# A change to a kernel

A Trainium2 kernel in raw Bass. Each change is traced through the code before it is run; then its result is given, and at the end why.

## The inputs

From the reference program:

~~~python
kernel_name = 'mk_macaron_d1_jaxref_r8_57b42b'
~~~

The reference program's inputs, by name, type and shape:

~~~text
L0_attn_x: float32 [32, 256, 128]
L0_attn_W_qk: float32 [128, 256]
L0_attn_b_qk: float32 [256]
L0_attn_W_v: float32 [128, 256]
L0_attn_b_v: float32 [256]
L0_attn_W_g: float32 [128, 256]
L0_attn_b_g: float32 [256]
L0_attn_W_o: float32 [256, 128]
L0_attn_b_o: float32 [128]
L0_ffn_Wfc_s: float32 [128, 512]
L0_ffn_bfc_s: float32 [512]
L0_ffn_Wproj_s: float32 [512, 128]
L0_ffn_bproj_s: float32 [128]
L0_ffn_Wr: float32 [128, 8]
L0_ffn_Wfc: float32 [8, 128, 512]
L0_ffn_bfc: float32 [8, 512]
L0_ffn_Wproj: float32 [8, 512, 128]
L0_ffn_bproj: float32 [8, 128]
~~~

## The kernel

This version passes the check below. Parts that the changes do not touch are left out, as marked.

~~~python
from contextlib import ExitStack
import numpy as np
import concourse.bass as bass
from concourse import mybir
F32 = mybir.dt.float32
F32R = mybir.dt.float32r
U32 = mybir.dt.uint32
I32 = mybir.dt.int32
ALU = mybir.AluOpType
ACT = mybir.ActivationFunctionType
AX = mybir.AxisListType
ds = bass.ds
P = 128
SEQ = 256
HEADS, KD, VD = 16, 8, 16
VB = HEADS * VD
HID = 512
NE = 8
EX = NE + 1
JOB = 512
SUB = JOB // P
CH = HID // P
TOKENS = 32 * SEQ
MOST = TOKENS // JOB
HALF_JOBS = MOST + NE - 1
JOBS = 2 * HALF_JOBS
LN_EPS = 1e-5
RMS_EPS = float(np.finfo(np.float32).eps)
DENOM_LO, DENOM_HI = 1.0, 50000.0
UP_RING, G_RING = 3, 16
PAIRS = HEADS // 2
QT = 4
S_RING, M_RING, A_RING, F_RING = 2, 3, 3, 2
ROUTE = 15
CAUSAL = 3 * P
C_ID, C_BEFORE, C_IOTA = 0, P, 2 * P
C_QLOW, C_KLOW = C_IOTA + NE, C_IOTA + NE + 1
C_LOWER = C_KLOW + 1
C_FULL = C_LOWER + NE * NE
C_JOB = C_FULL + MOST
C_SAME = C_JOB + HALF_JOBS
C_END = C_SAME + 2 * P
def ffn_phase(nc, m, name, load, store):
    tiles = m["tokens"] // JOB
    blocks = m["tokens"] // P
    all_jobs = tiles + JOBS
    middle = tiles + HALF_JOBS
    ctx = ExitStack()
    with ctx:
        def sb(n, shape, dt=F32):
            return ctx.enter_context(nc.sbuf_tensor(f"{name}_{n}", shape, dt))
        def pb(n, cols=512):
            return ctx.enter_context(nc.psum_tensor(f"{name}_{n}", [P, cols], F32))
        def sem(n):
            return ctx.enter_context(nc.semaphore(f"{name}_{n}"))
        x, w_hi, w_lo, const = m["x"], m["w_hi"], m["w_lo"], m["const"]
        ident, before = const[:, C_ID:C_ID + P], const[:, C_BEFORE:C_BEFORE + P]
        same_half = const[:, C_SAME:C_SAME + P]
        wr, biases = sb("wr", [P, NE]), sb("biases", [P, EX, CH + 1])
# ... lines 60 to 65 left out
        carrier = sb("carrier", [P, 1])
# ... lines 67 to 69 left out
        number, total = sb("number", [P, blocks]), sb("total", [P, 2 * NE])
        logits = sb("logits", [P, blocks, NE])
        chosen = sb("chosen", [P, NE, 2 * blocks])
        counts = sb("counts", [P, NE])
        ones = sb("ones", [P, P])
        passed = sb("passed", [P, 2 * NE, MOST])
        jobs_of, start, end, start_slot = (sb(n, [P, 2 * NE]) for n in ("jobs_of", "start", "end", "start_slot"))
        pairs = sb("pairs", [P, 2, NE, NE])
        ended, expert = sb("ended", [P, 2, HALF_JOBS, NE]), sb("expert", [P, JOBS])
        table = sb("table", [P, JOBS], I32)
        slot_f = sb("slot_f", [P, 2 * blocks])
        slot = sb("slot", [P, 2 * blocks], U32)
        xj = xf[1][:].rearrange("p (j c) -> p j c", j=SUB)
        x_hi, x_lo = sb("x_hi", [P, JOB], F32R), sb("x_lo", [P, JOB], F32R)
        h = [sb(f"h{i}", [P, 2 * JOB]) for i in range(4)]
        h_hi = [sb(f"h_hi{i}", [P, 2 * JOB], F32R) for i in range(2)]
        h_lo = [sb(f"h_lo{i}", [P, 2 * JOB], F32R) for i in range(2)]
        w_up = [sb(f"w_up{i}", [P, 2, HID], F32R) for i in range(2)]
        w_down = sb("w_down", [P, 2, HID], F32R)
        equal, key = (h[1][:, i * JOB:(i + 1) * JOB].rearrange("p (n e) -> p n e", e=NE) for i in range(2))
        counts_wide, slot_part = (h[i][:].rearrange("p (e c) -> p e c", e=NE) for i in range(2))
        bias_up, bias_down = [sb(f"bias_up{i}", [P, CH]) for i in range(2)], sb("bias_down", [P, 1])
        y_sb, y_rows = xf[0], sb("y_rows", [P, SUB, P])
        gathered_at = [h[i // 8][:, (i % 8) * P:(i % 8 + 1) * P] for i in range(G_RING)]
        stage = [h[i][:] for i in range(4)]
# ... lines 95 to 104 left out
        route, gap_done, egap_done, gate_step = sem("route"), sem("gap_done"), sem("egap_done"), sem("gate_step")
        counted, placed, totalled = sem("counted"), sem("placed"), sem("totalled")
        table_done, slots_done = sem("table_done"), sem("slots_done")
        x_loaded, x_turned, x_hi_done, x_lo_done = sem("x_loaded"), sem("x_turned"), sem("x_hi_done"), sem("x_lo_done")
        up_ready, down_ready = sem("up_ready"), sem("down_ready")
        up_done, gelu_done, hi_done, lo_done = sem("up_done"), sem("gelu_done"), sem("hi_done"), sem("lo_done")
        down_half, y_taken, y_turned = sem("down_half"), sem("y_taken"), sem("y_turned")
        rows_done, y_stored, x_updated = sem("rows_done"), sem("y_stored"), sem("x_updated")
# ... lines 113 to 117 left out
        STATS = 2 * SUB
        block = ctx.enter_context(nc.Block())
        def first(t):
            return isinstance(t, int) and t == 0
        def rows_of(dram, t, half):
            return dram[half][:, ds(SUB * t - SUB * (tiles + half * HALF_JOBS), SUB), :]
        @block.sync
        def _(sp):
            if load:
                sp.dma_start(x[:, 0:2 * SUB, :], m["x_dram"][:, 0:2 * SUB, :]).then_inc(loaded_x[0], 16)
                sp.dma_start(const[:], m["const_dram"]).then_inc(loaded_const, 16)
            for dst, src in ((wr[:], m["wr_dram"]), (biases[:], m["bias_dram"])):
                sp.dma_start(dst, src).then_inc(loaded_small, 16)
            if load:
                sp.dma_start(x[:, 2 * SUB:6 * SUB, :], m["x_dram"][:, 2 * SUB:6 * SUB, :]).then_inc(loaded_x[1], 16)
                for e in range(EX):
                    if e >= 4:
                        sp.wait_ge(w_lo_done, e - 3)
                    up, down = m["w_dram"][e]
                    sp.dma_start(stage[e % 4][:, 0:HID], up).then_inc(loaded_w[e], 16)
                    sp.dma_start(stage[e % 4][:, HID:].rearrange("p (c n) -> p c n", c=CH), down)\
                      .then_inc(loaded_w[e], 16)
                    if e == 1:
                        sp.dma_start(x[:, 6 * SUB:, :], m["x_dram"][:, 6 * SUB:, :]).then_inc(loaded_x[2], 16)
                sp.wait_ge(preset, 2)
                for t in range(JOBS):
                    at = SUB * (t % HALF_JOBS)
                    sp.dma_start(m["x_slots"][t // HALF_JOBS][:, at:at + SUB, :], y_rows[:]).then_inc(cleared, 16)
            def load_job(t, half=None):
                if not first(t):
                    sp.wait_ge(x_turned, t)
                src = rows_of(m["x_slots"], t, half) if half is not None else xn[:, ds(SUB * t, SUB), :]
                sp.dma_start(xj, src).then_inc(x_loaded, 16)
            sp.wait_ge(xn_done, blocks)
            sp.wait_ge(logits_done, tiles)
            load_job(0)
            with sp.Fori(1, tiles) as t:
                load_job(t)
            sp.wait_ge(scattered[0], 16 * (before_now + blocks))
            with sp.Fori(tiles, middle) as t:
                load_job(t, 0)
            sp.wait_ge(scattered[1], 16 * (before_now + blocks))
            with sp.Fori(middle, all_jobs) as t:
                load_job(t, 1)
            sp.wait_ge(y_stored, 16 * JOBS)
            if store:
                for t in range(tiles):
                    sp.wait_ge(combined, 2 * SUB * (t + 1))
                    sp.dma_start(m["out_dram"][:, SUB * t:SUB * (t + 1), :], x[:, SUB * t:SUB * (t + 1), :])\
                      .then_inc(stored, 16)
                sp.wait_ge(stored, 16 * tiles)
        @block.tensor
        def _(pe):
# ... lines 171 to 184 left out
            def place():
                pe.wait_ge(route, ROUTE)
                for e in range(NE):
                    last = pe.matmul(t_ps[:, e:e + 1], chosen[:, e, :], ones[:, 0:1], start=True, stop=True)
                last.then_inc(counted, 1)
                pe.wait_ge(route, ROUTE + 2)
                second = const[:, C_SAME + P:C_END]
                pe.matmul(b_ps[:, 0:NE], ones[:], counts[:], start=True, stop=True)
                pe.matmul(b_ps[:, NE:2 * NE], second, counts[:], start=True, stop=True).then_inc(totalled, 1)
                for e in range(NE):
                    out = r_ps[:, e * P:(e + 1) * P]
                    pe.matmul(out, before, chosen[:, e, :], start=True, stop=False)
                    last = pe.matmul(out, counts_wide[:, e, :], same_half, start=False, stop=True)
                last.then_inc(placed, 1)
# ... lines 199 to 203 left out
            def up(t, par, routed):
                pe.wait_ge(x_lo_done, t + 1)
                if routed:
                    pe.wait_ge(up_ready, t - tiles + 1)
                parts = (w_up[par][:, 0, :], w_up[par][:, 1, :]) if routed else (w_hi[:, 0, 0:HID], w_lo[:, 0, 0:HID])
                for c in range(CH):
                    q = CH * t + c
                    if c == 0 and not first(t) or c >= UP_RING:
                        pe.wait_ge(gelu_done, q if c == 0 else q - UP_RING + 1)
                    bank = up_ps[c % UP_RING]
                    hi, lo = (part[:, c * P:(c + 1) * P] for part in parts)
                    pe.matmul(bank[:], hi, x_hi[:], start=True, stop=False)
                    pe.matmul(bank[:], hi, x_lo[:], start=False, stop=False)
                    pe.matmul(bank[:], lo, x_hi[:], start=False, stop=True).then_inc(up_done, 1)
            def down(t, routed):
                if not first(t):
                    pe.wait_ge(y_taken, t)
                if routed:
                    pe.wait_ge(down_ready, t - tiles + 1)
                parts = (w_down[:, 0, :], w_down[:, 1, :]) if routed else (w_hi[:, 0, HID:], w_lo[:, 0, HID:])
                for c in range(CH):
                    if c % 2 == 0:
                        pe.wait_ge(lo_done, 2 * t + c // 2 + 1)
                    cols = slice((c % 2) * JOB, (c % 2 + 1) * JOB)
                    hi, lo = (part[:, c * P:(c + 1) * P] for part in parts)
                    a_hi, a_lo = h_hi[c // 2][:, cols], h_lo[c // 2][:, cols]
                    pe.matmul(y_ps[:], hi, a_hi, start=(c == 0), stop=False)
                    pe.matmul(y_ps[:], hi, a_lo, start=False, stop=False)
                    last = pe.matmul(y_ps[:], lo, a_hi, start=False, stop=(c == CH - 1))
                    if c % 2:
                        last.then_inc(down_half, 1)
            def back(t, routed):
                pe.wait_ge(y_taken, t + 1)
                if not routed:
                    if not first(t):
                        pe.wait_ge(x_updated, t)
                elif isinstance(t, int) and t == tiles:
                    pe.wait_ge(x_updated, tiles)
                else:
                    pe.wait_ge(rows_done, t - tiles)
                for j in range(SUB):
                    last = pe.transpose(b_ps[:, j * P:(j + 1) * P], y_sb[:, j * P:(j + 1) * P], ident)
                last.then_inc(y_turned, 1)
            def job(t, par, routed, before=None, two_before=None, more=True):
                up(t, par, routed)
                if more:
                    turn(t + 1)
                if two_before is not None:
                    back(t - 2, two_before)
                if before is not None:
                    down(t - 1, before)
            pe.wait_ge(preset, 1)
            pe.wait_ge(loaded_small, 32)
            if load:
# ... lines 258 to 279 left out
            job(all_jobs - 2, 0, True, True, True)
            job(all_jobs - 1, 1, True, True, True, more=False)
            back(all_jobs - 2, True)
            down(all_jobs - 1, True)
            back(all_jobs - 1, True)
        @block.scalar
        def _(act):
            def route_take(t):
                act.wait_ge(xn_turned, t + 1)
                if t >= 2:
                    act.wait_ge(logits_done, t - 1)
                act.activation(xf[t % 2][:], (t_ps, b_ps)[t % 2][:], ACT.Copy).then_inc(xf_done, 1)
            def split_weights(e):
                act.wait_ge(loaded_w[e], 32)
                act.activation(w_hi[:, e, :], stage[e % 4], ACT.Copy).then_inc(w_hi_done, 1)
            def take_x(t):
                act.wait_ge(x_turned, t + 1)
                if not first(t):
                    act.wait_ge(up_done, CH * t)
                act.activation(x_hi[:], t_ps[:], ACT.Copy).then_inc(x_hi_done, 1)
            def place_down(t):
                e = act.value_load(table[0:1, ds(t - tiles, 1)], min_val=1, max_val=NE)
                for i, part in enumerate((w_hi, w_lo)):
                    act.activation(w_down[:, i, :], part[:, ds(e, 1), HID:].squeeze(1), ACT.Copy)
                act.activation(bias_down[:], biases[:, ds(e, 1), CH:CH + 1].squeeze(1), ACT.Copy).then_inc(down_ready, 1)
            def hidden(t, par, routed, down_before):
                if routed:
                    act.wait_ge(up_ready, t - tiles + 1)
                bias = bias_up[par][:] if routed else biases[:, 0, 0:CH]
                for c in range(CH):
                    if c == 0 and down_before:
                        act.wait_ge(y_taken, t - 1)
                    if c % 2 == 0 and (not isinstance(t, int) or t >= 2):
                        act.wait_ge(lo_done, 2 * t - 3 + c // 2)
                    act.wait_ge(up_done, CH * t + c + 1)
                    act.activation(h[2 * par + c // 2][:, (c % 2) * JOB:(c % 2 + 1) * JOB], up_ps[c % UP_RING][:],
                                   ACT.Gelu_apprx_tanh, bias=bias[:, c:c + 1]).then_inc(gelu_done, 1)
                    if c == 1 and down_before:
                        place_down(t - 1)
            def take_y(t, routed):
                act.wait_ge(down_half, 2 * t + 2)
                if routed:
                    act.wait_ge(down_ready, t - tiles + 1)
                if not first(t):
                    act.wait_ge(y_turned, t)
                act.activation(y_sb[:], y_ps[:], ACT.Identity,
                               bias=bias_down[:] if routed else biases[:, 0, CH:CH + 1]).then_inc(y_taken, 1)
            def take_rows(t, half):
                act.wait_ge(y_turned, t + 1)
                if not isinstance(t, int) or t > tiles:
                    act.wait_ge(y_stored, 16 * (t - tiles))
                act.activation(y_rows[:].rearrange("p j c -> p (j c)"), b_ps[:], ACT.Copy).then_inc(rows_done, 1)
                act.wait_ge(rows_done, t - tiles + 1)
                act.dma_start(rows_of(m["y_slots"], t, half), y_rows[:]).then_inc(y_stored, 16)
            def job(t, par, routed, before=False, two_before=None, turn_next=True, half=0):
                if two_before is not None:
                    take_y(t - 2, two_before)
                hidden(t, par, routed, before)
                if turn_next:
                    take_x(t + 1)
                if two_before:
                    take_rows(t - 2, half)
# ... lines 342 to 347 left out
            job(0, 0, False)
            job(1, 1, False)
            with act.Fori(1, tiles // 2) as two:
                job(2 * two, 0, False, False, False)
                job(2 * two + 1, 1, False, False, False)
            act.wait_ge(table_done, 1)
            job(tiles, 0, True, False, False)
            job(tiles + 1, 1, True, True, False)
            if load:
                act.wait_ge(cleared, 16 * JOBS)
            job(tiles + 2, 0, True, True, True)
            job(tiles + 3, 1, True, True, True)
            with act.Fori(tiles // 2 + 2, middle // 2 + 1) as two:
                job(2 * two, 0, True, True, True)
                job(2 * two + 1, 1, True, True, True)
            job(middle + 1, 0, True, True, True)
            job(middle + 2, 1, True, True, True, half=1)
            with act.Fori(middle // 2 + 2, all_jobs // 2 - 1) as two:
                job(2 * two, 0, True, True, True, half=1)
                job(2 * two + 1, 1, True, True, True, half=1)
            job(all_jobs - 2, 0, True, True, True, half=1)
            job(all_jobs - 1, 1, True, True, True, turn_next=False, half=1)
            take_y(all_jobs - 2, True)
            act.wait_ge(y_taken, all_jobs - 1)
            place_down(all_jobs - 1)
            take_rows(all_jobs - 2, 1)
            take_y(all_jobs - 1, True)
            take_rows(all_jobs - 1, 1)
        @block.vector
        def _(dve):
            def route_stats(t):
                if load:
                    dve.wait_ge(loaded_x[0 if t < 2 else 1 if t < 6 else 2], 16)
                if t >= 2:
                    dve.wait_ge(rstd_done, t - 1)
# ... lines 383 to 396 left out
            def choose():
                wide = [P, blocks, NE]
                iota = const[:, C_IOTA:C_IOTA + NE].unsqueeze(1).to_broadcast(wide)
                dve.wait_ge(logits_done, tiles)
                dve.tensor_copy(logits[:].rearrange("p n e -> p (n e)"), r_ps[:, 0:blocks * NE]).then_inc(route, 1)
                for k in range(2):
                    base = 1 + 8 * k
                    one_hot = chosen[:].rearrange("p e (h k n) -> p k h n e", h=2, k=2)[:, k]
                    dve.wait_ge(route, base)
                    dve.tensor_reduce(best[k][:], logits[:], AX.X, ALU.max).then_inc(route, 1)
                    dve.wait_ge(route, base + 1)
                    dve.tensor_tensor(equal, logits[:], best[k][:].unsqueeze(2).to_broadcast(wide), ALU.is_equal)\
                       .then_inc(route, 1)
                    dve.wait_ge(route, base + 2)
                    dve.tensor_tensor(key, equal, iota, ALU.mult).then_inc(route, 1)
                    dve.wait_ge(route, base + 3)
                    dve.tensor_reduce(number[:], key, AX.X, ALU.min).then_inc(route, 1)
                    dve.wait_ge(route, base + 4)
                    for half in range(2):
                        rows = slice(half * blocks // 2, (half + 1) * blocks // 2)
                        dve.tensor_tensor(one_hot[:, half], number[:, rows].unsqueeze(2).to_broadcast([P, blocks // 2, NE]),
                                          iota[:, rows], ALU.is_equal).then_inc(route, 1)
                    if k == 0:
                        dve.wait_ge(route, base + 6)
                        for half in range(2):
                            rows = slice(half * blocks // 2, (half + 1) * blocks // 2)
                            dve.scalar_tensor_tensor(logits[:, rows], one_hot[:, half], -1e30, logits[:, rows],
                                                     ALU.mult, ALU.add).then_inc(route, 1)
                dve.tensor_tensor(gap[:], best[1][:], best[0][:], ALU.subtract).then_inc(gap_done, 1)
            def place():
                dve.wait_ge(counted, 1)
                dve.tensor_copy(counts[:], t_ps[:, 0:NE]).then_inc(route, 1)
                dve.tensor_copy(counts_wide, t_ps[:, 0:NE].unsqueeze(2).to_broadcast([P, NE, P])).then_inc(route, 1)
                dve.wait_ge(totalled, 1)
                halves = "p (h e) -> p h e"
                base = ROUTE + 2
                dve.tensor_copy(total[:], b_ps[:, 0:2 * NE]).then_inc(route, 1)
                dve.wait_ge(route, base + 1)
                dve.tensor_tensor(total[:, 0:NE], total[:, 0:NE], total[:, NE:], ALU.subtract).then_inc(route, 1)
                dve.wait_ge(route, base + 2)
                most = [P, 2 * NE, MOST]
                dve.tensor_tensor(passed[:], total[:].unsqueeze(2).to_broadcast(most),
                                  const[:, C_FULL:C_FULL + MOST].unsqueeze(1).to_broadcast(most), ALU.is_gt).then_inc(route, 1)
                dve.wait_ge(route, base + 3)
                dve.tensor_reduce(jobs_of[:], passed[:], AX.X, ALU.add).then_inc(route, 1)
                dve.wait_ge(route, base + 4)
                lower = const[:, C_LOWER:C_LOWER + NE * NE].rearrange("p (a b) -> p a b", a=NE)
                for half in range(2):
                    dve.tensor_tensor(pairs[:, half], jobs_of[:, half * NE:(half + 1) * NE].unsqueeze(1)
                                      .to_broadcast([P, NE, NE]), lower, ALU.mult).then_inc(route, 1)
                dve.wait_ge(route, base + 6)
                dve.tensor_reduce(start[:].rearrange(halves, h=2), pairs[:], AX.X, ALU.add).then_inc(route, 1)
                dve.wait_ge(route, base + 7)
                dve.tensor_tensor(end[:], start[:], jobs_of[:], ALU.add).then_inc(route, 1)
                dve.tensor_scalar(start_slot[:], start[:], float(JOB), None, ALU.mult).then_inc(route, 1)
                dve.wait_ge(route, base + 9)
                jobs = [P, HALF_JOBS, NE]
                for half in range(2):
                    dve.tensor_tensor(ended[:, half], end[:, half * NE:(half + 1) * NE].unsqueeze(1).to_broadcast(jobs),
                                      const[:, C_JOB:C_JOB + HALF_JOBS].unsqueeze(2).to_broadcast(jobs), ALU.is_le)\
                       .then_inc(route, 1)
                dve.wait_ge(route, base + 11)
                dve.tensor_reduce(expert[:].rearrange("p (h j) -> p h j", h=2), ended[:], AX.X, ALU.add).then_inc(route, 1)
                dve.wait_ge(route, base + 12)
                dve.tensor_scalar(expert[:], expert[:], float(NE - 1), 1.0, ALU.min, ALU.add).then_inc(route, 1)
                dve.wait_ge(route, base + 13)
                dve.tensor_copy(table[:], expert[:]).then_inc(table_done, 1)
                dve.wait_ge(placed, 1)
                wide = [P, NE, blocks]
                for half in range(2):
                    cols = slice(half * blocks, (half + 1) * blocks)
                    dve.tensor_tensor(slot_part[:, :, cols], r_ps[:].rearrange("p (e c) -> p e c", e=NE)[:, :, cols],
                                      start_slot[:, half * NE:(half + 1) * NE].unsqueeze(2).to_broadcast(wide), ALU.add)\
                       .then_inc(route, 1)
                dve.wait_ge(route, base + 15)
                dve.tensor_tensor(slot_part, slot_part, chosen[:], ALU.mult).then_inc(route, 1)
                dve.wait_ge(route, base + 16)
                dve.tensor_reduce(slot_f[:], slot_part.rearrange("p e c -> p c e"), AX.X, ALU.add).then_inc(route, 1)
                dve.wait_ge(route, base + 17)
                dve.tensor_copy(slot[:], slot_f[:]).then_inc(slots_done, 1)
            def split_x(t):
                dve.wait_ge(x_hi_done, t + 1)
                dve.tensor_tensor(x_lo[:], t_ps[:], x_hi[:].bitcast(F32), ALU.subtract).then_inc(x_lo_done, 1)
            def split_h(t, par, s):
                buf = h[2 * par + s]
                dve.wait_ge(gelu_done, CH * t + 2 * s + 2)
                if not first(t):
                    dve.wait_ge(down_half, 2 * t - 1 + s)
                dve.tensor_copy(h_hi[s][:], buf[:]).then_inc(hi_done, 1)
                dve.wait_ge(hi_done, 2 * t + s + 1)
                dve.tensor_tensor(h_lo[s][:], buf[:], h_hi[s][:].bitcast(F32), ALU.subtract).then_inc(lo_done, 1)
            def place_up(t, par):
                e = dve.value_load(table[0:1, ds(t - tiles, 1)], min_val=1, max_val=NE)
                dve.wait_ge(gelu_done, CH * (t - 1))
                dve.memset(carrier[:], 0.0)
                for i, part in enumerate((w_hi, w_lo)):
                    dve.tensor_copy(w_up[par][:, i, :], part[:, ds(e, 1), 0:HID].squeeze(1))
                dve.tensor_copy(bias_up[par][:], biases[:, ds(e, 1), 0:CH].squeeze(1)).then_inc(up_ready, 1)
            def update(t):
                dve.wait_ge(y_turned, t + 1)
                rows = x[:, ds(SUB * t, SUB), :].rearrange("p j c -> p (j c)")
                dve.scalar_tensor_tensor(rows, b_ps[:], 0.5, rows, ALU.mult, ALU.add).then_inc(x_updated, 1)
            def job(t, par, updates=True, turn_next=True, routed_next=True):
                if turn_next and routed_next:
                    place_up(t + 1, 1 - par)
                if turn_next:
                    split_x(t + 1)
                if updates:
                    update(t - 2)
                split_h(t, par, 0)
                split_h(t, par, 1)
            def combine(half, k):
# ... lines 509 to 514 left out
                dve.scalar_tensor_tensor(x[:, n, :], y, gate[:, choice, n:n + 1], x[:, n, :],
                                         ALU.mult, ALU.add).then_inc(combined, 1)
            dve.memset(half_neg[:], -0.5)
            dve.memset(eps[:], LN_EPS)
# ... lines 519 to 532 left out
            choose()
            place()
            split_x(0)
            job(0, 0, updates=False, routed_next=False)
            job(1, 1, updates=False, routed_next=False)
            with dve.Fori(1, tiles // 2 - 1) as two:
                job(2 * two, 0, routed_next=False)
                job(2 * two + 1, 1, routed_next=False)
            job(tiles - 2, 0, routed_next=False)
            dve.wait_ge(table_done, 1)
            for t in range(tiles - 1, tiles + 2):
                job(t, t % 2)
            with dve.Fori(tiles // 2 + 1, all_jobs // 2 - 1) as two:
# ... lines 546 to 549 left out
            dve.wait_ge(egap_done, 1)
            dve.tensor_scalar(egap1[:], egap[:], 2.0, 2.0, ALU.mult, ALU.add).then_inc(gate_step, 1)
            dve.wait_ge(gate_step, 1)
            dve.reciprocal(gate[:, 0, :], egap1[:]).then_inc(gate_step, 1)
# ... lines 554 to 562 left out
        def _(pool):
            pool.wait_ge(preset, 1)
            for t in range(tiles):
                pool.wait_ge(stats_step, STATS * (t + 1))
                if t:
                    pool.wait_ge(rstd_done, t)
                pool.tensor_tensor(veps[:], mv[t % 2][:, :, 1], eps[:], ALU.add).then_inc(var_eps, 1)
                pool.wait_ge(var_eps, t + 1)
                if t >= 2:
                    pool.wait_ge(xn_done, SUB * (t - 1))
                pool.tensor_tensor(rstd[t % 2][:], veps[:], half_neg[:], ALU.pow).then_inc(rstd_done, 1)
            pool.wait_ge(slots_done, 1)
            pool.wait_ge(xn_done, blocks)
            if load:
                pool.wait_ge(cleared, 16 * JOBS)
            def slots_of(half, k):
                col = half * blocks + (k % 2) * (blocks // 2) + k // 2
                return bass.IndirectOffsetOnAxis(ap=slot[:, col:col + 1], axis=0)
            for half in range(2):
                for k in range(blocks):
                    pool.indirect_dma_start(m["x_slot_rows"][half], slots_of(half, k), xn[:, half * blocks // 2 + k // 2, :], None)\
                        .then_inc(scattered[half], 16)
            pool.wait_ge(gap_done, 1)
            pool.tensor_tensor(egap[:], euler[:], gap[:], ALU.pow).then_inc(egap_done, 1)
            for half in range(2):
                pool.wait_ge(scattered[half], 16 * (before_now + blocks))
            pool.wait_ge(x_loaded, 16 * tiles)
            pool.wait_ge(y_stored, 16 * HALF_JOBS)
            for k in range(blocks):
                pool.indirect_dma_start(xn[:, k, :], None, m["y_slot_rows"][0], slots_of(0, k)).then_inc(gathered_half, 16)
            pool.wait_ge(lo_done, 2 * all_jobs)
            pool.wait_ge(y_stored, 16 * JOBS)
            for k in range(blocks):
                if k >= G_RING:
                    pool.wait_ge(combined, blocks + k - G_RING + 1)
                pool.indirect_dma_start(gathered_at[k % G_RING], None, m["y_slot_rows"][1], slots_of(1, k))\
                    .then_inc(gathered[k % G_RING], 16)
def retention_phase(nc, m):
    seqs = m["tokens"] // SEQ
    TB = SEQ // P
    ctx = ExitStack()
    with ctx:
        def sb(n, shape, dt=F32):
            return ctx.enter_context(nc.sbuf_tensor(f"ret_{n}", shape, dt))
        def pb(n, shape):
            return ctx.enter_context(nc.psum_tensor(f"ret_{n}", shape, F32))
        def sem(n):
            return ctx.enter_context(nc.semaphore(f"ret_{n}"))
# ... lines 611 to 637 left out
        carrier = sb("carrier", [P, 1])
# ... lines 639 to 664 left out
        STATS, NORM = 2 * TB, 5
        VG_ITEMS = TB
        ITEMS = QT + VG_ITEMS
        block = ctx.enter_context(nc.Block())
        def first(b):
            return isinstance(b, int) and b == 0
        def last_use(p, ring):
            return p - ring if p >= ring else max(q for q in range(PAIRS) if q % ring == p) - PAIRS
        @block.sync
        def _(sp):
            for dst, src in ((w_qk, m["w_qk_dram"]), (w_vg, m["w_vg_dram"]), (wo[:], m["w_o_dram"]), (bqk[:], m["b_qk_dram"]),
                             (bvg[:], m["b_vg_dram"].partition_broadcast(P)),
                             (bo[:], m["b_o_dram"].partition_broadcast(P))):
                sp.dma_start(dst, src).then_inc(loaded, 16)
            sp.wait_ge(split_lo, 2)
            sp.dma_start(mask[:], m["mask_dram"]).then_inc(loaded_mask, 16)
        @block.tensor
        def _(pe):
# ... lines 683 to 838 left out
        def _(act):
            def take_x(b):
                act.wait_ge(xn_turned, b + 1)
                if not first(b):
                    act.wait_ge(projected, ITEMS * b)
                act.activation(x_hi[:], t_ps[:, 0:SEQ], ACT.Copy).then_inc(x_hi_done, 1)
            def take_qk(b, par, g):
                act.wait_ge(projected, ITEMS * b + g + 1)
# ... lines 847 to 853 left out
                for k in range(2):
                    act.activation(f[g % F_RING][:, k, :], p_ps[:, k, :], ACT.Identity,
                                   bias=bqk[:, 2 * g + k:2 * g + k + 1]).then_inc(f_done, 1)
            def magnitudes(b, p):
                act.wait_ge(mask_done, PAIRS * b + p + 1)
# ... lines 859 to 861 left out
            def evict_r(b):
                act.wait_ge(mixed, PAIRS * (b + 1))
                if not first(b):
                    act.wait_ge(r_back, b)
                act.activation(r_turned[:], r_ps[:], ACT.Copy).then_inc(r_evicted, 1)
            def take_r(b):
                act.wait_ge(r_back, b + 1)
                if not first(b):
                    act.wait_ge(gated_turned, b)
                act.activation(r_sb[:], t_ps[:], ACT.Copy).then_inc(r_taken, 1)
                if not first(b):
                    act.wait_ge(out_done, b)
                act.activation(square[:], t_ps[:], ACT.Square).then_inc(square_done, 1)
            def take_sums(b):
                act.wait_ge(summed, PAIRS * (b + 1))
                if not first(b):
                    act.wait_ge(sums_turned, b)
                act.activation(sums[:], a_ps[:, 0:SEQ], ACT.Copy).then_inc(sums_taken, 1)
            def take_gated(b):
                act.wait_ge(gated_turned, b + 1)
                act.wait_ge(norm_step, NORM * (b + 1))
                act.activation(gated_t[:], t_ps[:], ACT.Copy).then_inc(gated_t_done, 1)
            def root(b):
                act.wait_ge(norm_step, NORM * b + 4)
# ... lines 886 to 943 left out
            def split_x(b):
                dve.wait_ge(x_hi_done, b + 1)
                dve.tensor_tensor(x_lo[:], t_ps[:, 0:SEQ], x_hi[:].bitcast(F32), ALU.subtract).then_inc(x_lo_done, 1)
# ... lines 947 to 999 left out
            def update(b):
                dve.wait_ge(out_done, b + 1)
                dve.wait_ge(bias_added, b + 1)
                rows = x[:, ds(TB * b, TB), :].rearrange("p j c -> p (j c)")
                dve.tensor_tensor(rows, t_ps[:, 0:SEQ], rows, ALU.add).then_inc(x_updated, 1)
# ... lines 1005 to 1069 left out
        def _(pool):
            def prep_rstd(b):
                pool.wait_ge(stats_step, STATS * (b + 1))
                if not first(b):
                    pool.wait_ge(xn_done, TB * b)
                pool.tensor_tensor(veps[:], mv[:, :, 1], eps[:], ALU.add).then_inc(var_eps, 1)
                pool.wait_ge(var_eps, b + 1)
                pool.tensor_tensor(rstd[:], veps[:], half_neg[:], ALU.pow).then_inc(rstd_done, 1)
            def add_bias(b):
                pool.wait_ge(xn_done, TB * (b + 1))
                rows = x[:, ds(TB * b, TB), :]
                pool.tensor_tensor(rows, rows, bo[:].unsqueeze(1).to_broadcast([P, TB, P]), ALU.add).then_inc(bias_added, 1)
            def apply_gates(b, par):
                pool.wait_ge(r_taken, b + 1)
                flat = r_sb[:].rearrange("p (j c) -> p j c", j=TB)
                pool.tensor_tensor(flat, flat, gates[par][:], ALU.mult).then_inc(r_gated, 1)
            def sequence(b, par, prep=True):
                if prep:
                    add_bias(b + 1)
                if not first(b):
                    apply_gates(b - 1, 1 - par)
                if prep and not (isinstance(b, int) and b == seqs - 2):
                    prep_rstd(b + 2)
            pool.wait_ge(preset, 3)
            prep_rstd(0)
            pool.wait_ge(loaded, 96)
            add_bias(0)
            prep_rstd(1)
            sequence(0, 0)
            sequence(1, 1)
            with pool.Fori(1, seqs // 2 - 1) as two:
                sequence(2 * two, 0)
                sequence(2 * two + 1, 1)
            sequence(seqs - 2, 0)
            sequence(seqs - 1, 1, prep=False)
            apply_gates(seqs - 1, 1)
def build(nc, x, const, mask, w_qk, b_qk, w_vg, b_vg, w_o, b_o, wfc_s, wproj_s, wr, wfc, wproj, biases,
# ... lines 1107 to 1109 left out
    with ctx:
        def sb(n, shape, dt=F32):
            return ctx.enter_context(nc.sbuf_tensor(n, shape, dt))
        m = {
            "tokens": tokens,
            "scattered": [ctx.enter_context(nc.semaphore(f"scattered{i}")) for i in range(2)],
            "gathered_half": ctx.enter_context(nc.semaphore("gathered_half")),
            "gathered": [ctx.enter_context(nc.semaphore(f"gathered{i}")) for i in range(G_RING)],
            "x": sb("x", [P, tokens // P, P]),
            "w_hi": sb("w_hi", [P, EX, 2 * HID], F32R),
            "w_lo": sb("w_lo", [P, EX, 2 * HID], F32R),
# ... lines 1121 to 1140 left out
    blocks = (full[P:, :, P:], full[:P, :, :P], full[:P, :, P:])
    return np.ascontiguousarray(np.concatenate(blocks, axis=2)).astype(np.float32)
# ... lines 1143 to 1150 left out
    half = np.arange(P) // (P // 2)
# ... lines 1152 to 1157 left out
def kernel(L0_attn_x, L0_attn_W_qk, L0_attn_b_qk, L0_attn_W_v, L0_attn_b_v, L0_attn_W_g, L0_attn_b_g,
# ... lines 1159 to 1186 left out
    for name, a in arrays.items():
        a = np.ascontiguousarray(a)
        feeds[f"in_{name}"] = a
        args.append(nc.dram_tensor(f"in_{name}", a.shape, mybir.dt.from_np(a.dtype), kind="ExternalInput").ap())
    for name in ("x_slots", "y_slots"):
        args.append([nc.dram_tensor(f"{name}{half}", (HALF_JOBS * JOB, P), F32).ap() for half in range(2)])
    args.append(nc.dram_tensor("out", feeds["in_x"].shape, F32, kind="ExternalOutput").ap())
# ... lines 1194 to 1197 left out
~~~

## The check

Each version is built for the chip and then run in the instruction-level simulator with its race detector on. The run must end, and the outputs must be finite and agree with the reference within bounds. A version can fail by a data race, a semaphore race, a deadlock, NaN or inf, wrong values, a read of memory that it has not written, or a refusal by the build. The simulator fills memory that was never written with NaN and refuses most reads of bytes that still belong to an earlier tile. The race detector takes semaphore waits and drains, with what follows from them, as order. Queue order serves between TensorE's matmuls and transposes, except in the row-tile case below; on another engine it does not order a compute instruction's write after an earlier compute instruction's read, whatever the distance. It also counts as data races, when nothing orders them, two engines on one PSUM bank and 32-partition quadrant, reads included; two matmuls from different row tiles of one tiling mode into one bank and quadrant; and two Pool instructions in which different Q7 cores both read or both write the same 16 partitions, the cores being counted from each operand's start partition. A wait on an engine's compute instruction covers its earlier compute instructions. Most reads of SBUF or PSUM bytes last written under another tensor's name are refused, padding included.

## Change 1, to the kernel above

~~~diff
--- before.py
+++ after.py
@@ -72,12 +72,10 @@
         chosen = sb("chosen", [P, NE, 2 * blocks])
         counts = sb("counts", [P, NE])
         ones = sb("ones", [P, P])
-        passed = sb("passed", [P, 2 * NE, MOST])
         jobs_of, start, end, start_slot = (sb(n, [P, 2 * NE]) for n in ("jobs_of", "start", "end", "start_slot"))
         pairs = sb("pairs", [P, 2, NE, NE])
-        ended, expert = sb("ended", [P, 2, HALF_JOBS, NE]), sb("expert", [P, JOBS])
+        expert = sb("expert", [P, JOBS])
         table = sb("table", [P, JOBS], I32)
-        slot_f = sb("slot_f", [P, 2 * blocks])
         slot = sb("slot", [P, 2 * blocks], U32)
         xj = xf[1][:].rearrange("p (j c) -> p j c", j=SUB)
         x_hi, x_lo = sb("x_hi", [P, JOB], F32R), sb("x_lo", [P, JOB], F32R)
@@ -85,10 +83,13 @@
         h_hi = [sb(f"h_hi{i}", [P, 2 * JOB], F32R) for i in range(2)]
         h_lo = [sb(f"h_lo{i}", [P, 2 * JOB], F32R) for i in range(2)]
         w_up = [sb(f"w_up{i}", [P, 2, HID], F32R) for i in range(2)]
-        w_down = sb("w_down", [P, 2, HID], F32R)
+        w_down = [sb(f"w_down{i}", [P, 2, HID], F32R) for i in range(2)]
         equal, key = (h[1][:, i * JOB:(i + 1) * JOB].rearrange("p (n e) -> p n e", e=NE) for i in range(2))
         counts_wide, slot_part = (h[i][:].rearrange("p (e c) -> p e c", e=NE) for i in range(2))
-        bias_up, bias_down = [sb(f"bias_up{i}", [P, CH]) for i in range(2)], sb("bias_down", [P, 1])
+        passed = h[2][:, 0:2 * NE * MOST].rearrange("p (n m) -> p n m", m=MOST)
+        ended = h[3][:, 0:2 * HALF_JOBS * NE].rearrange("p (h j e) -> p h j e", h=2, e=NE)
+        slot_f = h[3][:, JOB:JOB + 2 * blocks]
+        bias_up, bias_down = ([sb(f"bias_{n}{i}", [P, k]) for i in range(2)] for n, k in (("up", CH), ("down", 1)))
         y_sb, y_rows = xf[0], sb("y_rows", [P, SUB, P])
         gathered_at = [h[i // 8][:, (i % 8) * P:(i % 8 + 1) * P] for i in range(G_RING)]
         stage = [h[i][:] for i in range(4)]
@@ -148,17 +149,40 @@
                     sp.wait_ge(x_turned, t)
                 src = rows_of(m["x_slots"], t, half) if half is not None else xn[:, ds(SUB * t, SUB), :]
                 sp.dma_start(xj, src).then_inc(x_loaded, 16)
+            def place_up(t, par):
+                e = sp.value_load(table[0:1, ds(t - tiles, 1)], min_val=1, max_val=NE)
+                sp.wait_ge(gelu_done, CH * (t - 1))
+                for i, part in enumerate((w_hi, w_lo)):
+                    sp.dma_start(w_up[par][:, i, :].bitcast(F32), part[:, ds(e, 1), 0:HID].squeeze(1).bitcast(F32)).then_inc(up_ready, 16)
+                sp.dma_start(bias_up[par][:], biases[:, ds(e, 1), 0:CH].squeeze(1)).then_inc(up_ready, 16)
+            def place_down(t, par):
+                e = sp.value_load(table[0:1, ds(t - tiles, 1)], min_val=1, max_val=NE)
+                sp.wait_ge(y_taken, t - 1)
+                for i, part in enumerate((w_hi, w_lo)):
+                    sp.dma_start(w_down[par][:, i, :].bitcast(F32), part[:, ds(e, 1), HID:].squeeze(1).bitcast(F32)).then_inc(down_ready, 16)
+                sp.dma_start(bias_down[par][:], biases[:, ds(e, 1), CH:CH + 1].squeeze(1)).then_inc(down_ready, 16)
+            def load_routed(t, par, half, placed_before=True):
+                load_job(t, half)
+                place_up(t, par)
+                if placed_before:
+                    place_down(t - 1, 1 - par)
             sp.wait_ge(xn_done, blocks)
             sp.wait_ge(logits_done, tiles)
             load_job(0)
             with sp.Fori(1, tiles) as t:
                 load_job(t)
             sp.wait_ge(scattered[0], 16 * (before_now + blocks))
-            with sp.Fori(tiles, middle) as t:
-                load_job(t, 0)
+            sp.wait_ge(table_done, 1)
+            load_routed(tiles, 0, 0, placed_before=False)
+            with sp.Fori(tiles // 2, middle // 2) as two:
+                load_routed(2 * two + 1, 1, 0)
+                load_routed(2 * two + 2, 0, 0)
             sp.wait_ge(scattered[1], 16 * (before_now + blocks))
-            with sp.Fori(middle, all_jobs) as t:
-                load_job(t, 1)
+            with sp.Fori(middle // 2, all_jobs // 2 - 1) as two:
+                load_routed(2 * two + 1, 1, 1)
+                load_routed(2 * two + 2, 0, 1)
+            load_routed(all_jobs - 1, 1, 1)
+            place_down(all_jobs - 1, 1)
             sp.wait_ge(y_stored, 16 * JOBS)
             if store:
                 for t in range(tiles):
@@ -204,7 +228,7 @@
             def up(t, par, routed):
                 pe.wait_ge(x_lo_done, t + 1)
                 if routed:
-                    pe.wait_ge(up_ready, t - tiles + 1)
+                    pe.wait_ge(up_ready, 48 * (t - tiles + 1))
                 parts = (w_up[par][:, 0, :], w_up[par][:, 1, :]) if routed else (w_hi[:, 0, 0:HID], w_lo[:, 0, 0:HID])
                 for c in range(CH):
                     q = CH * t + c
@@ -215,12 +239,12 @@
                     pe.matmul(bank[:], hi, x_hi[:], start=True, stop=False)
                     pe.matmul(bank[:], hi, x_lo[:], start=False, stop=False)
                     pe.matmul(bank[:], lo, x_hi[:], start=False, stop=True).then_inc(up_done, 1)
-            def down(t, routed):
+            def down(t, par, routed):
                 if not first(t):
                     pe.wait_ge(y_taken, t)
                 if routed:
-                    pe.wait_ge(down_ready, t - tiles + 1)
-                parts = (w_down[:, 0, :], w_down[:, 1, :]) if routed else (w_hi[:, 0, HID:], w_lo[:, 0, HID:])
+                    pe.wait_ge(down_ready, 48 * (t - tiles + 1))
+                parts = (w_down[par][:, 0, :], w_down[par][:, 1, :]) if routed else (w_hi[:, 0, HID:], w_lo[:, 0, HID:])
                 for c in range(CH):
                     if c % 2 == 0:
                         pe.wait_ge(lo_done, 2 * t + c // 2 + 1)
@@ -251,7 +275,7 @@
                 if two_before is not None:
                     back(t - 2, two_before)
                 if before is not None:
-                    down(t - 1, before)
+                    down(t - 1, 1 - par, before)
             pe.wait_ge(preset, 1)
             pe.wait_ge(loaded_small, 32)
             if load:
@@ -280,7 +304,7 @@
             job(all_jobs - 2, 0, True, True, True)
             job(all_jobs - 1, 1, True, True, True, more=False)
             back(all_jobs - 2, True)
-            down(all_jobs - 1, True)
+            down(all_jobs - 1, 1, True)
             back(all_jobs - 1, True)
         @block.scalar
         def _(act):
@@ -297,33 +321,24 @@
                 if not first(t):
                     act.wait_ge(up_done, CH * t)
                 act.activation(x_hi[:], t_ps[:], ACT.Copy).then_inc(x_hi_done, 1)
-            def place_down(t):
-                e = act.value_load(table[0:1, ds(t - tiles, 1)], min_val=1, max_val=NE)
-                for i, part in enumerate((w_hi, w_lo)):
-                    act.activation(w_down[:, i, :], part[:, ds(e, 1), HID:].squeeze(1), ACT.Copy)
-                act.activation(bias_down[:], biases[:, ds(e, 1), CH:CH + 1].squeeze(1), ACT.Copy).then_inc(down_ready, 1)
-            def hidden(t, par, routed, down_before):
+            def hidden(t, par, routed):
                 if routed:
-                    act.wait_ge(up_ready, t - tiles + 1)
+                    act.wait_ge(up_ready, 48 * (t - tiles + 1))
                 bias = bias_up[par][:] if routed else biases[:, 0, 0:CH]
                 for c in range(CH):
-                    if c == 0 and down_before:
-                        act.wait_ge(y_taken, t - 1)
                     if c % 2 == 0 and (not isinstance(t, int) or t >= 2):
                         act.wait_ge(lo_done, 2 * t - 3 + c // 2)
                     act.wait_ge(up_done, CH * t + c + 1)
                     act.activation(h[2 * par + c // 2][:, (c % 2) * JOB:(c % 2 + 1) * JOB], up_ps[c % UP_RING][:],
                                    ACT.Gelu_apprx_tanh, bias=bias[:, c:c + 1]).then_inc(gelu_done, 1)
-                    if c == 1 and down_before:
-                        place_down(t - 1)
-            def take_y(t, routed):
+            def take_y(t, par, routed):
                 act.wait_ge(down_half, 2 * t + 2)
                 if routed:
-                    act.wait_ge(down_ready, t - tiles + 1)
+                    act.wait_ge(down_ready, 48 * (t - tiles + 1))
                 if not first(t):
                     act.wait_ge(y_turned, t)
                 act.activation(y_sb[:], y_ps[:], ACT.Identity,
-                               bias=bias_down[:] if routed else biases[:, 0, CH:CH + 1]).then_inc(y_taken, 1)
+                               bias=bias_down[par][:] if routed else biases[:, 0, CH:CH + 1]).then_inc(y_taken, 1)
             def take_rows(t, half):
                 act.wait_ge(y_turned, t + 1)
                 if not isinstance(t, int) or t > tiles:
@@ -331,10 +346,10 @@
                 act.activation(y_rows[:].rearrange("p j c -> p (j c)"), b_ps[:], ACT.Copy).then_inc(rows_done, 1)
                 act.wait_ge(rows_done, t - tiles + 1)
                 act.dma_start(rows_of(m["y_slots"], t, half), y_rows[:]).then_inc(y_stored, 16)
-            def job(t, par, routed, before=False, two_before=None, turn_next=True, half=0):
+            def job(t, par, routed, two_before=None, turn_next=True, half=0):
                 if two_before is not None:
-                    take_y(t - 2, two_before)
-                hidden(t, par, routed, before)
+                    take_y(t - 2, par, two_before)
+                hidden(t, par, routed)
                 if turn_next:
                     take_x(t + 1)
                 if two_before:
@@ -348,30 +363,28 @@
             job(0, 0, False)
             job(1, 1, False)
             with act.Fori(1, tiles // 2) as two:
-                job(2 * two, 0, False, False, False)
-                job(2 * two + 1, 1, False, False, False)
+                job(2 * two, 0, False, False)
+                job(2 * two + 1, 1, False, False)
             act.wait_ge(table_done, 1)
-            job(tiles, 0, True, False, False)
-            job(tiles + 1, 1, True, True, False)
+            job(tiles, 0, True, False)
+            job(tiles + 1, 1, True, False)
             if load:
                 act.wait_ge(cleared, 16 * JOBS)
-            job(tiles + 2, 0, True, True, True)
-            job(tiles + 3, 1, True, True, True)
+            job(tiles + 2, 0, True, True)
+            job(tiles + 3, 1, True, True)
             with act.Fori(tiles // 2 + 2, middle // 2 + 1) as two:
-                job(2 * two, 0, True, True, True)
-                job(2 * two + 1, 1, True, True, True)
-            job(middle + 1, 0, True, True, True)
-            job(middle + 2, 1, True, True, True, half=1)
+                job(2 * two, 0, True, True)
+                job(2 * two + 1, 1, True, True)
+            job(middle + 1, 0, True, True)
+            job(middle + 2, 1, True, True, half=1)
             with act.Fori(middle // 2 + 2, all_jobs // 2 - 1) as two:
-                job(2 * two, 0, True, True, True, half=1)
-                job(2 * two + 1, 1, True, True, True, half=1)
-            job(all_jobs - 2, 0, True, True, True, half=1)
-            job(all_jobs - 1, 1, True, True, True, turn_next=False, half=1)
-            take_y(all_jobs - 2, True)
-            act.wait_ge(y_taken, all_jobs - 1)
-            place_down(all_jobs - 1)
+                job(2 * two, 0, True, True, half=1)
+                job(2 * two + 1, 1, True, True, half=1)
+            job(all_jobs - 2, 0, True, True, half=1)
+            job(all_jobs - 1, 1, True, True, turn_next=False, half=1)
+            take_y(all_jobs - 2, 0, True)
             take_rows(all_jobs - 2, 1)
-            take_y(all_jobs - 1, True)
+            take_y(all_jobs - 1, 1, True)
             take_rows(all_jobs - 1, 1)
         @block.vector
         def _(dve):
@@ -435,10 +448,10 @@
                 dve.tensor_tensor(total[:, 0:NE], total[:, 0:NE], total[:, NE:], ALU.subtract).then_inc(route, 1)
                 dve.wait_ge(route, base + 2)
                 most = [P, 2 * NE, MOST]
-                dve.tensor_tensor(passed[:], total[:].unsqueeze(2).to_broadcast(most),
+                dve.tensor_tensor(passed, total[:].unsqueeze(2).to_broadcast(most),
                                   const[:, C_FULL:C_FULL + MOST].unsqueeze(1).to_broadcast(most), ALU.is_gt).then_inc(route, 1)
                 dve.wait_ge(route, base + 3)
-                dve.tensor_reduce(jobs_of[:], passed[:], AX.X, ALU.add).then_inc(route, 1)
+                dve.tensor_reduce(jobs_of[:], passed, AX.X, ALU.add).then_inc(route, 1)
                 dve.wait_ge(route, base + 4)
                 lower = const[:, C_LOWER:C_LOWER + NE * NE].rearrange("p (a b) -> p a b", a=NE)
                 for half in range(2):
@@ -456,7 +469,7 @@
                                       const[:, C_JOB:C_JOB + HALF_JOBS].unsqueeze(2).to_broadcast(jobs), ALU.is_le)\
                        .then_inc(route, 1)
                 dve.wait_ge(route, base + 11)
-                dve.tensor_reduce(expert[:].rearrange("p (h j) -> p h j", h=2), ended[:], AX.X, ALU.add).then_inc(route, 1)
+                dve.tensor_reduce(expert[:].rearrange("p (h j) -> p h j", h=2), ended, AX.X, ALU.add).then_inc(route, 1)
                 dve.wait_ge(route, base + 12)
                 dve.tensor_scalar(expert[:], expert[:], float(NE - 1), 1.0, ALU.min, ALU.add).then_inc(route, 1)
                 dve.wait_ge(route, base + 13)
@@ -471,9 +484,9 @@
                 dve.wait_ge(route, base + 15)
                 dve.tensor_tensor(slot_part, slot_part, chosen[:], ALU.mult).then_inc(route, 1)
                 dve.wait_ge(route, base + 16)
-                dve.tensor_reduce(slot_f[:], slot_part.rearrange("p e c -> p c e"), AX.X, ALU.add).then_inc(route, 1)
+                dve.tensor_reduce(slot_f, slot_part.rearrange("p e c -> p c e"), AX.X, ALU.add).then_inc(route, 1)
                 dve.wait_ge(route, base + 17)
-                dve.tensor_copy(slot[:], slot_f[:]).then_inc(slots_done, 1)
+                dve.tensor_copy(slot[:], slot_f).then_inc(slots_done, 1)
             def split_x(t):
                 dve.wait_ge(x_hi_done, t + 1)
                 dve.tensor_tensor(x_lo[:], t_ps[:], x_hi[:].bitcast(F32), ALU.subtract).then_inc(x_lo_done, 1)
@@ -485,20 +498,11 @@
                 dve.tensor_copy(h_hi[s][:], buf[:]).then_inc(hi_done, 1)
                 dve.wait_ge(hi_done, 2 * t + s + 1)
                 dve.tensor_tensor(h_lo[s][:], buf[:], h_hi[s][:].bitcast(F32), ALU.subtract).then_inc(lo_done, 1)
-            def place_up(t, par):
-                e = dve.value_load(table[0:1, ds(t - tiles, 1)], min_val=1, max_val=NE)
-                dve.wait_ge(gelu_done, CH * (t - 1))
-                dve.memset(carrier[:], 0.0)
-                for i, part in enumerate((w_hi, w_lo)):
-                    dve.tensor_copy(w_up[par][:, i, :], part[:, ds(e, 1), 0:HID].squeeze(1))
-                dve.tensor_copy(bias_up[par][:], biases[:, ds(e, 1), 0:CH].squeeze(1)).then_inc(up_ready, 1)
             def update(t):
                 dve.wait_ge(y_turned, t + 1)
                 rows = x[:, ds(SUB * t, SUB), :].rearrange("p j c -> p (j c)")
                 dve.scalar_tensor_tensor(rows, b_ps[:], 0.5, rows, ALU.mult, ALU.add).then_inc(x_updated, 1)
-            def job(t, par, updates=True, turn_next=True, routed_next=True):
-                if turn_next and routed_next:
-                    place_up(t + 1, 1 - par)
+            def job(t, par, updates=True, turn_next=True):
                 if turn_next:
                     split_x(t + 1)
                 if updates:
@@ -533,13 +537,12 @@
             choose()
             place()
             split_x(0)
-            job(0, 0, updates=False, routed_next=False)
-            job(1, 1, updates=False, routed_next=False)
+            job(0, 0, updates=False)
+            job(1, 1, updates=False)
             with dve.Fori(1, tiles // 2 - 1) as two:
-                job(2 * two, 0, routed_next=False)
-                job(2 * two + 1, 1, routed_next=False)
-            job(tiles - 2, 0, routed_next=False)
-            dve.wait_ge(table_done, 1)
+                job(2 * two, 0)
+                job(2 * two + 1, 1)
+            job(tiles - 2, 0)
             for t in range(tiles - 1, tiles + 2):
                 job(t, t % 2)
             with dve.Fori(tiles // 2 + 1, all_jobs // 2 - 1) as two:
~~~

### Trace

1. The diff in order.
 - Allocations: `passed`, `ended` and `slot_f` become views of `h[2]` and `h[3]`. `w_down` and `bias_down` become pairs.
 - SP: gains `place_up`, `place_down` and `load_routed`, with DMAs into `w_up`, `bias_up`, `w_down` and `bias_down` counted on `up_ready` and `down_ready`. The routed loops are unrolled by two.
 - PE: waits become 48 per job, and `down` takes a parity.
 - ACT: loses `place_down` and its `y_taken` wait. `take_y` takes a parity.
 - DVE: the three views are used, and `place_up` goes with its `gelu_done` wait, carrier memset and `table_done` wait.

2. View sizes. MOST = 16, HALF_JOBS = 23, blocks = 64, tiles = 16, middle = 39, all_jobs = 62. `passed` takes 2·8·16 = 256 columns of `h[2]`. `ended` takes 2·23·8 = 368 columns of `h[3]`. `slot_f` takes columns 512 to 639 of `h[3]`. `h` has 1024 columns, so nothing overlaps.

3. Do the views collide with job 1's GELU output? ACT writes `h[2]` and `h[3]` after `up_done`. The first `up` waits `x_lo_done` 1, and `split_x(0)` comes after `place()` on DVE, including the copy reading `slot_f`. A wait on that instruction covers the earlier ones, so this side is ordered. On the earlier side, stage use of `h[2]` and `h[3]` ends with experts 6 and 7. DVE's part of `split_weights` is left out. Stage slots 0 and 1 are already reused by `counts_wide` and `slot_part`, and slot 0 holds expert 8, later than both; the remaining ordering is not printed.

4. Space. Growth is 4096 + 4 for the second `w_down` and `bias_down`. Removal is 1024 + 1472 + 512 = 3008. Net is about +1.1 KiB. The large printed items are `x` 32768, `w_hi` and `w_lo` 73728, `h` 16384, `h_hi` and `h_lo` 16384, `w_up` 8192, `w_down` 8192, `x_hi` and `x_lo` 4096, `y_rows` 2048, `const` 2500, `logits` 2048 and `chosen` 4096. The allocations of `xn`, `xf` and the gate tensors are left out, so the exact total cannot be formed. A refusal for space is not shown.

5. Loop indices on SP. After job 16 alone, `two` = 8..18 gives jobs 17..38. Then `scattered[1]` is awaited and `two` = 19..29 gives 39..60, then 61. Odd jobs use parity 1 and even jobs parity 0. `place_down` runs for 16..60 inside and 61 at the end. All 46 jobs are placed once, and the half switches exactly at 39.

6. Buffer reuse. Does `place_up(t)` overwrite weights still in use? It waits `gelu_done` 4(t-1), meaning jobs through t-2 are through GELU. This follows `up_done` of t-2, the last reader of `w_up[par]`, and ACT's reads of `bias_up[par]`. For `place_down(t)`, `y_taken` t-1 means `take_y(t-2)` is done, which waited for `down_half` 2(t-2)+2. So `w_down[par]` and `bias_down[par]` are free. The data writes are safe after their readers.

7. Operands. The source and destination of each weight DMA are both bitcast to F32, so no cast is involved and SP can issue it. The registers come from `table`, after SP's `table_done` wait. The dynamic slices stay within experts 1..8. The removed carrier memset had no printed reader.

8. Deadlock? `load_routed(t)` needs `x_turned` t, then `gelu_done` 4(t-1), then `y_taken` t-2. The last comes from `take_y(t-3)`, at the start of ACT job t-1. It needs `down(t-3)`, whose weights SP issued in `load_routed(t-2)`. PE and ACT need up weights of t-1 there, issued in `load_routed(t-1)`. The chain goes backward only. The tail, `place_down(61)`, waits `y_taken` 60, from `take_y(59)` in ACT job 61; that job needs `place_up(61)`, issued before it. No cycle.

9. Semaphore counts. Each `place_up` issues three DMAs adding 16 each to `up_ready`. PE `up(16)` and ACT `hidden(16)` wait for 48. Can only job 16's three DMAs supply it? Between `place_up(16)` and `place_up(17)` SP executes `load_job(17)`, which waits `x_turned` 17, then `wait_ge(gelu_done, 64)`.
 - `x_turned` 17 is turn(16), issued in PE's `job(15)` after `up(15)`. That job is not routed and does not wait on `up_ready`.
 - `gelu_done` 64 is reached by jobs 0..15, and ACT's `hidden(15)` does not wait on `up_ready` either.
 So job 17's three DMAs can be issued while job 16's three are outstanding.

10. Does one SP queue rescue this? The Trainium skill's DMA page says completion is not FIFO per issuing engine, and that two in-flight DMAs sharing one semaphore can let a wait pass before the first has landed, because the later one's engine completions fill the count. With six DMAs outstanding, up to 96 increments are possible, and the wait for 48 can be met by a mixture. The queue gives no order.

11. Middle trip, t = 30. `place_up(30)` waits `gelu_done` 116, jobs 0..28. That implies `up_ready` reached 48·13 = 624 for job 28, but not 672 for job 29. PE's wait for 672 before `up(29)` can therefore be met by job 30's increments. The intervening `place_down(28)` awaited `y_taken` 27, which concerns job 26. At the last trip, `place_up(61)` awaits jobs through 59, leaving job 60 open the same way.

12. `down_ready` likewise. `place_down(17)` awaits `y_taken` 16, that is `take_y(15)`, which is not routed and has no `down_ready` wait. Its preceding `place_up(18)` awaits `gelu_done` 68, that is job 16's GELU, which needs only up weights. Job 16's down DMAs may remain open while job 17's start, so the wait for 48 in `down(16)` is ambiguous. The old code had one engine instruction per job as incrementer, completed in order.

13. Do the other DMA semaphores excuse it? `y_stored` is awaited before each next store, through `wait_ge(y_stored, 16 * (t - tiles))`. `loaded_w[e]` and `gathered[...]` use separate semaphores, and `cleared` is awaited at its total. The new intermediate 48-step waits have neither protection.

14. Weighing. Space and the hidden weight-split order remain unseen but have no demonstrated fault. Indices, data reuse and progress hold. The shared `up_ready` is met first, at job 16, and follows from missing order on every schedule; `down_ready` comes next. A resulting read of unlanded weights would be the consequence of the same ambiguity. The forecast is a semaphore race on `up_ready`; the main doubt is whether the detector treats the consecutive SP DMAs as distinct completions.

Verdict before the run: it fails with a semaphore race (chance of passing: 19 in 100).

### Result

The version failed with a semaphore race.

~~~text
SemaphoreRace: PE (I-1007) waits for semaphore $158 ffn1_up_ready >= 48, which can be met by SP (I-168) (incremented it to 16), SP (I-171) (incremented it to 32), SP (I-178) (incremented it to 48) and also by SP (I-171) (incremented it to 32), SP (I-178) (incremented it to 48), SP (I-222) (incremented it to 64): on hardware the wait may pass after either.
~~~

## Trying a fix

Step 9 found it: PE's wait for `ffn1_up_ready` 48 should count job 16's I-168, I-171 and I-178, but job 17's I-222 can replace I-168. Steps 11 and 12 extend it to later jobs and `down_ready`; each batch must land before the next is issued.

~~~diff
--- before.py
+++ after.py
@@ -167,4 +167,6 @@
                 if placed_before:
                     place_down(t - 1, 1 - par)
+                    sp.wait_ge(down_ready, 48 * (t - tiles))
+                sp.wait_ge(up_ready, 48 * (t - tiles + 1))
             sp.wait_ge(xn_done, blocks)
             sp.wait_ge(logits_done, tiles)
~~~

At the end of `load_routed(t)`, SP waits for every increment issued so far on both semaphores, so later ones are ordered after those counted by PE and ACT. The last `place_down(61)` has no successor. The DMAs awaited are already issued, so no cycle is added, and neither a count nor space changes. The remaining risk is a fault in the left-out lines or the moved copies that the first message hid. Chance of passing: 83 in 100.

The patched version passed the check.

The pass confirms that the fault is cured; the patched version was not run on a chip. The patch gives up the overlap between successive jobs' weight DMAs and holds `load_job(t + 1)` behind them, more order than needed. "each batch must land before the next is issued" is too strong: one semaphore per buffer also separates the counts. The message names no job, but it gives I-222 as the increment to 64, the fourth on `up_ready`; job 16 issues only three, so I-222 is job 17's.

## Why change 1 failed

The deciding rule comes from the Trainium skill's DMA page: DMAs in flight on one semaphore can fill each other's count, even from one issuing engine. Before the change, one DVE instruction per job added 1 to `up_ready`, and one ACT instruction did so for `down_ready`, each completed in its engine's order. A chip would be harmed: PE could multiply with weights that have not landed, and the GELU could read such a bias (not run).

The trace in hindsight. The forecast was right. Steps 9 and 10 decided it.

Step 8 is false at "PE and ACT need up weights of t-1 there": `take_y(t-3)` precedes `hidden(t-1)` in ACT's job, and `down(t-3)` is in PE job t-2, so up weights through t-2 suffice. "That job needs place_up(61)" is true of ACT's job 61, whose `hidden(61)` waits for it, but `take_y(59)` stands before `hidden(61)` and does not need it. Its finding of no cycle survives.

The result settles step 14's doubt: SP's DMAs count as separate completions. Step 12's `down_ready` fault is absent from the patched version: SP waits for `down_ready` 48 at the end of `load_routed(17)`, before `place_down(17)` issues its DMAs. Step 3 left the weight-split order open on left-out lines, and step 4 the space total; the patched version keeps both and passes.

To carry over. When copies counted by one in-order engine instruction become DMAs on a shared semaphore, check whether the next group's DMAs can start while a wait for the current group's full count has not passed and the increments that it counts have not all landed. Either let the issuer wait for the full count first, or give each buffer its own semaphore and make the same check for each.
